# A change to a kernel

A Trainium2 kernel in raw Bass. Each change is traced through the code before it is run; then its result is given, and at the end why.

## The inputs

The reference program's inputs, by name, type and shape:

~~~text
x: float32 [1, 128, 256]
ctx_768: float32 [1, 12544, 192]
L0_xattn_Wq: float32 [256, 256]
L0_xattn_bq: float32 [256]
L0_xattn_Wk: float32 [192, 256]
L0_xattn_bk: float32 [256]
L0_xattn_Wv: float32 [192, 256]
L0_xattn_bv: float32 [256]
L0_xattn_W1: float32 [256, 512]
L0_xattn_b1: float32 [512]
L0_xattn_W2: float32 [512, 256]
L0_xattn_b2: float32 [256]
L0_attn_c_attn_w: float32 [256, 768]
L0_attn_c_attn_b: float32 [768]
L0_attn_c_proj_w: float32 [256, 256]
L0_attn_c_proj_b: float32 [256]
L0_ffn_Wg: float32 [256, 8]
L0_ffn_bg: float32 [8]
L0_ffn_W1: float32 [8, 256, 1024]
L0_ffn_b1: float32 [8, 1024]
L0_ffn_W2: float32 [8, 1024, 256]
L0_ffn_b2: float32 [8, 256]
L1_xattn_Wq: float32 [256, 1024]
L1_xattn_Wk: float32 [192, 1024]
L1_xattn_Wv: float32 [192, 1024]
L1_xattn_Wo: float32 [1024, 256]
L1_xattn_bo: float32 [256]
L1_attn_W: float32 [256, 256]
L1_ffn_router_kernel_DE: float32 [256, 8]
L1_ffn_kernel_gating_EDF: float32 [8, 256, 512]
L1_ffn_kernel_up_EDF: float32 [8, 256, 512]
L1_ffn_kernel_down_EFD: float32 [8, 512, 256]
~~~

## The kernel

This version passes the check below. Parts that the changes do not touch are left out, as marked.

~~~python
from contextlib import ExitStack
import numpy as np
import concourse.bass as bass
from concourse import mybir
F32 = mybir.dt.float32
F16 = mybir.dt.float16
ALU = mybir.AluOpType
ACT = mybir.ActivationFunctionType
AX = mybir.AxisListType
P = 128
EPS = 1e-5
H = 16
VS = 32.0
EXP_SHIFT = 8 * 0.6931471805599453
VS16 = float(np.array([VS, VS], np.float16).view(np.float32)[0])
class Settle:
    def __init__(self, engine, sem):
        self.engine, self.sem, self.n = engine, sem, 0
    def __call__(self, ins):
        self.n += 1
        ins.then_inc(self.sem, 1)
        self.engine.wait_ge(self.sem, self.n)
def bc(ap, axis, shape):
    return ap.unsqueeze(axis).to_broadcast(shape)
def by_rows(region, a, n):
    return region[:, 0:a * n].rearrange("p (a n) -> p a n", a=a)
def perceiver_kernel(nc, d, out):
    _, N_TOK, D = d["x"].shape
    _, M, C = d["ctx_768"].shape
    NE = d["L0_ffn_Wg"].shape[1]
# ... lines 31 to 33 left out
    NT = M // P
    CH = 7
    NCH = NT // CH
    assert NT % CH == 0
    CW = CH * C
    MAXC = 448
    MAXB = 2
    CLEN = CH * P
    assert CLEN == MAXB * MAXC
    CB = C - P
    NF, NF1 = F0 // P, F1 // P
    with ExitStack() as ctx:
        def sb(name, shape, dt):
            return ctx.enter_context(nc.sbuf_tensor(name, shape, dt))
        def sem(name):
            return ctx.enter_context(nc.semaphore(name))
# ... lines 50 to 68 left out
        W = sb("W", [P, 15680], F32)
# ... lines 70 to 83 left out
        ps = ctx.enter_context(nc.psum_tensor("ps", [P, 8, 512], F32))
        col_in = att[:, 0:P]
        bk_scaled = small[:, 234:236]
        def dram(name, shape, dt=F16):
            return nc.dram_tensor(name, shape, dt, kind="Internal").ap()
# ... lines 89 to 96 left out
        POOL_SPLITS = 4
        COLS_IN, TAIL_IN, GATE_IN = 6 * 16, 14 * 16, 16 * 16
        PROJ_IN = (3 * 16, 6 * 16)
        WV_IN = (2 * 16, 4 * 16)
        REST_IN = (3 * 16, 4 * 16)
        def exp0_in(e):
            return 32 * (e // 3 + 1)
        dve_own, pool_own = sem("dve_own"), sem("pool_own")
        constants, rows_blank, keys_const = sem("constants"), sem("rows_blank"), sem("keys_const")
        col_blank, ident16_made, cols_turned, cols_made = (
            sem(n) for n in ("col_blank", "ident16_made", "cols_turned", "cols_made"))
        ctx_hi_cast, ctx_split = sem("ctx_hi_cast"), sem("ctx_split")
        ab_turned, lo_turned = sem("ab_turned"), sem("lo_turned")
        hi_out, b_out, lo_out = (sem(n) for n in ("hi_out", "b_out", "lo_out"))
        ln_var, ln_rstd, ln_xn, ln_turned, ln_made = (
            sem(n) for n in ("ln_var", "ln_rstd", "ln_xn", "ln_turned", "ln_made"))
        q_projected, q_hi, q_low, q_placed = (sem(n) for n in ("q_projected", "q_hi", "q_low", "q_placed"))
        wk_scaled, wk_made, wv_made = sem("wk_scaled"), sem("wk_made"), sem("wv_made")
        max_scored, max_reduced, max_copied, max_merged, maxima_made, shift_made, shift_turned, rows_made = (
            sem(n) for n in ("max_scored", "max_reduced", "max_copied", "max_merged", "maxima_made", "shift_made",
                             "shift_turned", "rows_made"))
        keys_summed, keys_hi, keys_low = (sem(n) for n in ("keys_summed", "keys_hi", "keys_low"))
        values_summed, values_hi, values_made = (sem(n) for n in ("values_summed", "values_hi", "values_made"))
        values0_summed, values0_out = sem("values0_summed"), sem("values0_out")
        scored, exped, low_made, weighed, att_made = (
            sem(n) for n in ("scored", "exped", "low_made", "weighed", "att_made"))
        outT_made, outT_turned = sem("outT_made"), sem("outT_turned")
        tail_blank = sem("tail_blank")
        step_pe, step_act, step_dve = sem("step_pe"), sem("step_act"), sem("step_dve")
        gate_in, gate_exped, gate_made, gate_pr = (sem(n) for n in ("gate_in", "gate_exped", "gate_made", "gate_pr"))
        x_made = sem("x_made")
        hid_summed, hid_made, hid_act, exp_summed, exp_added = (
            sem(n) for n in ("hid_summed", "hid_made", "hid_act", "exp_summed", "exp_added"))
        CL, row = {}, 0
        for name, n in (("L0_xattn_bq", 2), ("L0_xattn_bk", 2), ("L0_xattn_bv", 2), ("L0_xattn_b1", 4),
                        ("L0_attn_c_attn_b", 4), ("L0_ffn_b1", NE * F0 // P)):
            CL[name] = row
            row += n
        BR = {name: n for n, name in enumerate(("L0_xattn_b2", "L0_attn_c_attn_b", "L0_attn_c_proj_b",
                                                "L1_xattn_bo", "L0_ffn_bg"))}
        def col(name, i):
            return cols[:, CL[name] + i:CL[name] + i + 1]
        def row_select(name):
            return ident[0:8, BR[name]:BR[name] + 1].to_broadcast([8, P])
        class XA:
            pass
        L0, L1 = XA(), XA()
        L0.n, L0.dh, L0.hp, L0.inner = 0, 16, 8, 256
        L0.wq, L0.wk, L0.wv = W[:, 0:512], W[:, 512:1024], W[:, 1024:1536]
        L0.wk16 = wv16[:, :, 256:512]
# ... lines 147 to 149 left out
        L0.dram = dram("keys0_hi", (256, M)), dram("keys0_low", (256, M))
        L0.every, L0.shift_rows = 8, slice(96, 128)
        L1.n, L1.dh, L1.hp, L1.inner = 1, 64, 2, 1024
        L1.wq, L1.wk = W[:, 0:2048], W[:, 2048:4096]
        L1.wv, L1.wo = stage[:, 0:2048], stage[:, 2048:4096]
        L1.wk16 = spare.rearrange("p (a n) -> p a n", a=4)
        L1.running = W[:, 7168:14336].bitcast(F16).rearrange("p (h k) -> p h k", h=H)
        L1.k_parts = ([p16_flat[:, n * CLEN:(n + 1) * CLEN] for n in range(4)]
                      + [W[:, 14784 + 448 * n:14784 + 448 * (n + 1)].bitcast(F16) for n in range(2)])
        L1.copied = [r.bitcast(F16) for r in (att[:, 0:448], att[:, 448:896], W[:, 14336:14784])]
        L1.dram = dram("keys1_hi", (1024, M)), dram("keys1_low", (1024, M))
        L1.every, L1.shift_rows = 4, slice(64, 96)
        for L in (L0, L1):
            L.nI = L.inner // P
            L.nB = NCH * L.nI
        L0.k0, L1.k0 = 0, L0.nB
        L0.gw, L1.gw = 256, 512
        L1.vw, L1.per_bank = 2 * L1.dh + 2, 3
        QUERIES = (1, 2)
        W1_OFF, W2_OFF, CA_OFF = 7616, 8640, 9664
        def wview(off, a, b):
            return W[:, off:off + a * b].rearrange("p (a b) -> p a b", a=a)
        def v_tile(n):
            w = 8 * L1.vw
            return v16[:, n % 2 * w:(n % 2 + 1) * w].rearrange("p (h c) -> p h c", h=8)
# ... lines 175 to 180 left out
        def turns_of(L):
            turns = [("ab", 0, 0), ("lo", 0, 0)] if L is L0 else []
            turns.append(("keys", 0, 0))
            for b in range(L.nB):
# ... lines 185 to 195 left out
        TURNS = (turns_of(L0), turns_of(L1))
        def is_direct(L, c, h):
            return (h + c) % L.every == 1
        N_RED, N_COP, N_MRG, PREV = {}, {}, {}, {}
        for L in (L0, L1):
            for c in range(NCH):
                for h in range(H):
                    begun = any((L.n, k, h) in N_COP for k in range(c))
                    if is_direct(L, c, h):
                        N_RED[L.n, c, h] = len(N_RED) + 1
                    else:
                        N_COP[L.n, c, h] = len(N_COP) + 1
                        if begun:
                            N_MRG[L.n, c, h] = len(N_MRG) + 1
                            PREV[L.n, c, h] = max(k for k in range(c) if (L.n, k, h) in N_COP)
        def n_max(L, c, h):
            return (L.n * NCH + c) * H + h + 1
        def k_part(L, b, part):
            return L.k_parts[2 * ((L.k0 + b) % 3) + part]
        def part_stores(L, c):
            last = L.k0 + (c + 1) * L.nI - 1
            return [16 * ((last - n) // 3 + 1) for n in range(3)]
# ... lines 218 to 222 left out
                return [(hi_out, n + 1), (b_out, n + 1)]
            if kind == "lo":
                return [(lo_out, n + 1)]
            if kind == "keys":
                return [(keys_low, L.k0 + n + 1)]
            if kind == "values":
                return [(values0_out, 2 * n + h + 1)]
            if is_direct(L, n, h):
                return [(max_reduced, N_RED[L.n, n, h])]
            return [(max_copied, N_COP[L.n, n, h])]
        KW0 = [r.bitcast(F16).rearrange("p (s k) -> p s k", s=8) for r in (stage[:, 0:3584], W[:, 1536:5120])]
        p_whole = [p16_flat.bitcast(F32), W[:, 5568:7616]]
        VW0 = L0.dh + 1
        VT0, VROW = H * VW0, CH * H * VW0 + 16
        VPARTS = ((0, 4), (4, CH))
        v_out = spare.bitcast(F32)
        v_in = [W[:, 11200 + n * VROW:11200 + (n + 1) * VROW] for n in range(2)]
        values_dram = dram("values0", (NCH, P, VROW), F32)
        O0_BANK, T0_BANK = 6, 7
        KW1 = [[W[:, o:o + 3584].bitcast(F16).rearrange("p (h k) -> p h k", h=8) for o in (7168 * n, 7168 * n + 3584)]
               for n in range(2)]
        V1_BANK, O1_BANK = 4, 5
        def n_scored1(g, t, j):
            return 2 * NT + (g * NT + t) * 2 + j + 1
        def out_cols(h):
            o = (h % L1.per_bank) * L1.vw
            return ps[:, O1_BANK + h // L1.per_bank, o:o + L1.vw]
        def p_split(part, b, j):
            o = (2 * part + b) * 1024 + j * 512
            return p16_flat[:, o:o + 512]
        EXPERT0 = (stage[:, 0:4096], W[:, 11200:15296], W[:, 0:4096])
        halves = [t[:, n * (M // 2):(n + 1) * (M // 2)].bitcast(F32) for n in range(2) for t in (ctxT_a_hi, ctxT_a_lo, ctxT_b)]
        EXPERT1 = [r[:, 0:3072] for r in halves] + [W[:, 0:3072], W[:, 3072:6144]]
        wa, wr = by_rows(W[:, 14336:14848], 2, D), by_rows(W[:, 14848:14864], 2, NE)
        sa_attT = scratch[:, 0:2 * P].rearrange("p (a q) -> p a q", a=2)
        ff_hT = scratch[:, 256:256 + 4 * P].rearrange("p (a q) -> p a q", a=4)
        qkT = scratch[:, 0:512].rearrange("p (a q) -> p a q", a=4)
        v_tok = scratch[:, 512:768]
        sa_spread = scratch[:, 768:768 + 2048].rearrange("p (h q) -> p h q", h=H)
        sa_probT = scratch[:, 768:768 + 2048].rearrange("p (h q) -> p h q", h=H)
        sa_prob = scratch[:, 2816:2816 + 2048].rearrange("p (h q) -> p h q", h=H)
        wT = scratch[0:8, 4480:4480 + P]
        hT2 = [scratch[:, 1024 * n:1024 * (n + 1)].rearrange("p (f q) -> p f q", f=NF) for n in range(2)]
# ... lines 266 to 274 left out
        D_AT, D_HID, D_SPREAD, D_CENTRED, D_PT, D_ATT, D_VCEN, D_VROWS = range(1, 9)
        def sync(sp):
            def load_blocks(s, region, src):
                a, n = src.shape[0] // P, src.shape[1]
                sp.dma_start(by_rows(region, a, n), src.rearrange("(a p) n -> p a n", p=P)).then_inc(s, 16)
            def load_split(s, region, src):
                n = src.shape[1]
                sp.dma_start(region[:, 0:n], src[0:P, :]).then_inc(s, 16)
                sp.dma_start(region[0:CB, n:2 * n], src[P:C, :]).then_inc(s, 16)
            ctx_dram = d["ctx_768"][0].rearrange("(p t) c -> p (t c)", p=P)
            def load_chunk(c):
                if c >= 3:
                    sp.wait_ge(ctx_hi_cast, c - 2)
                    sp.wait_ge(ctx_split, c - 2)
                sp.dma_start(ctx32[c % 3], ctx_dram[:, c * CW:(c + 1) * CW]).then_inc(ld_ctx[c % 3], 16)
            def store_keys(L, b):
                c, i = b // L.nI, b % L.nI
                n = L.k0 + b
                rows, ks = slice(i * P, (i + 1) * P), slice(c * CLEN, (c + 1) * CLEN)
                sp.wait_ge(keys_hi, n + 1)
                sp.dma_start(L.dram[0][rows, ks], k_part(L, b, 0)).then_inc(st_hi[n % 3], 16)
                sp.wait_ge(keys_low, n + 1)
                sp.dma_start(L.dram[1][rows, ks], k_part(L, b, 1)).then_inc(st_low[n % 3], 16)
            def wait_stores(L, c):
                for n, value in enumerate(part_stores(L, c)):
                    sp.wait_ge(st_hi[n], value)
                    sp.wait_ge(st_low[n], value)
            def load_keys0(c):
                wait_stores(L0, c)
                if c >= 2:
                    sp.wait_ge(scored, 2 * (c - 1) * CH)
                for r, part in enumerate((0, 1, 0)):
                    src = L0.dram[part][:, c * CLEN:(c + 1) * CLEN].rearrange("(s p) k -> p s k", p=32)
                    sp.dma_start(KW0[c % 2][32 * r:32 * (r + 1), :, :], src).then_inc(ld_keys[c % 2], 16)
            def store_values(c):
                for u, (a, b) in enumerate(VPARTS):
                    own = slice(a * VT0, b * VT0 if u == 0 else VROW)
                    sp.wait_ge(values0_out, 2 * c + u + 1)
                    sp.dma_start(values_dram[c, :, own], v_out[:, own]).then_inc(st_val[u], 16)
            def load_values0(c):
                for u in range(2):
                    sp.wait_ge(st_val[u], 16 * (c + 1))
                if c >= 2:
                    sp.wait_ge(weighed, (c - 1) * CH)
                sp.dma_start(v_in[c % 2], values_dram[c]).then_inc(ld_val[c % 2], 16)
            def load_keys1(n):
                g, c = n // NCH, n % NCH
                wait_stores(L1, c)
                if n >= 2:
                    sp.wait_ge(scored, n_scored1((n - 2) // NCH, ((n - 2) % NCH + 1) * CH - 1, 1))
                both, hi = KW1[n % 2]
                ks, rows = slice(c * CLEN, (c + 1) * CLEN), slice(g * 512, (g + 1) * 512)
                for dst, part in ((both[0:64, :, :], 0), (both[64:P, :, :], 1), (hi[0:64, :, :], 0)):
                    src = L1.dram[part][rows, ks].rearrange("(h p) k -> p h k", p=64)
                    sp.dma_start(dst, src).then_inc(ld_keys[n % 2], 16)
# ... lines 330 to 371 left out
            def load_expert0(e):
                region = EXPERT0[e % 3]
                load_blocks(ld_exp[e % 3], region[:, 0:2048], d["L0_ffn_W1"][e])
                load_blocks(ld_exp[e % 3], region[:, 2048:4096], d["L0_ffn_W2"][e])
            for c in range(2, NCH):
                load_keys0(c)
                load_values0(c)
            sp.wait_ge(scored, 2 * NT)
            load_expert0(0)
            load_expert0(2)
            sp.wait_ge(weighed, NT)
            load_expert0(1)
            for e in range(1, NE + 1):
# ... lines 385 to 395 left out
            def load_expert1(e):
                region = EXPERT1[e]
                load_blocks(ld_exp1[e], region[:, 0:1024], d["L1_ffn_kernel_gating_EDF"][e])
                load_blocks(ld_exp1[e], region[:, 1024:2048], d["L1_ffn_kernel_up_EDF"][e])
                load_blocks(ld_exp1[e], region[:, 2048:3072], d["L1_ffn_kernel_down_EFD"][e])
# ... lines 401 to 413 left out
            for n in range(2, 2 * NCH):
                load_keys1(n)
                if n == NCH + NCH // 2 + 2:
                    sp.wait_ge(values_summed, NT + NT // 2)
                    for e in range(3):
                        load_expert1(e)
            sp.wait_ge(scored, n_scored1(1, (NCH - 1) * CH - 1, 1))
            for e in (6, 7):
                load_expert1(e)
            sp.wait_ge(values_summed, 2 * NT)
            for e in (3, 4, 5):
                load_expert1(e)
# ... lines 426 to 430 left out
            def rsqrt_var(k):
                rstd = small[:, 8:9]
                pool.wait_ge(ln_var, k + 1)
                pool.tensor_tensor(rstd, rstd, minus_half[:, :], ALU.pow).then_inc(ln_rstd, 1)
            def split_weights16(w, dst, n):
                top, rest = w[:, 0:n], w[0:CB, n:2 * n]
                settle(pool.tensor_scalar(top, top, VS, None, ALU.mult))
                settle(pool.tensor_copy(dst[:, 0, :], top))
                settle(pool.tensor_tensor(dst[:, 1, :], top, dst[:, 0, :], ALU.subtract))
                settle(pool.tensor_scalar(rest, rest, VS, None, ALU.mult))
                settle(pool.tensor_copy(dst[0:CB, 2, :], rest))
                settle(pool.tensor_tensor(dst[0:CB, 3, :], rest, dst[0:CB, 2, :], ALU.subtract))
                return pool.tensor_copy(dst[CB:P, 2, :], rest)
# ... lines 444 to 537 left out
        def tensor(pe):
            def mm(out_, lhsT, rhs, start, stop, **kw):
                return pe.matmul(out_, lhsT, rhs, start=start, stop=stop, **kw)
            def turn_xn(k, bank):
                pe.wait_ge(ln_xn, k + 1)
                pe.transpose(ps[:, bank, 0:P], xn[:, 0:P], ident[:, :])
                pe.transpose(ps[:, bank, P:2 * P], xn[:, P:2 * P], ident[:, :]).then_inc(ln_turned, 1)
            def project_q(L):
                wq = by_rows(L.wq, 2, L.inner)
                pe.wait_ge(ld_w, PROJ_IN[L.n])
                pe.wait_ge(ln_made, 1 if L is L0 else 4)
                for i in range(L.nI):
                    o = ps[:, 7, i * P:(i + 1) * P] if L is L0 else ps[:, 6 + i // 4, i % 4 * P:(i % 4 + 1) * P]
                    for a in range(2):
                        ins = mm(o, wq[:, a, i * P:(i + 1) * P], xnT[:, a, :], a == 0, a == 1)
                    if L is L0 or i == L.nI - 1:
                        ins.then_inc(q_projected, 1)
            def turn_ab(c, slot):
                c16 = ctx16[c % 4]
                hi, b = (ps[:, 2 * slot + n, :].bitcast(F16) for n in range(2))
                pe.wait_ge(ctx_split, c + 1)
                for t in range(CH):
                    pe.transpose(hi[:, t * P:(t + 1) * P], c16[:, t, 0:P], ident16[:, :])
                for t in range(CH):
                    s = slice(t * P, (t + 1) * P)
                    pe.transpose(b[0:CB, s], c16[:, t, P:C], ident16[:, :])
                    ins = pe.transpose(b[CB:P, s], c16[:, t, C + P:2 * C], ident16[:, :])
                ins.then_inc(ab_turned, 1)
            def turn_lo(c, slot):
                lo = ps[:, 2 * slot, :].bitcast(F16)
                for t in range(CH):
                    ins = pe.transpose(lo[:, t * P:(t + 1) * P], ctx16[c % 4][:, t, C:C + P], ident16[:, :])
                ins.then_inc(lo_turned, 1)
# ... lines 571 to 587 left out
            def score_maxima(L, c, h, slot):
                b = c * L.nI + h // L.hp
                pe.wait_ge(keys_hi, L.k0 + b + 1)
                hs = slice(h * P, (h + 1) * P)
                for n in range(MAXB):
                    ins = mm(ps[:, 2 * slot + n, 0:MAXC], q_max[:, hs],
                             k_part(L, b, 0)[:, n * MAXC:(n + 1) * MAXC], True, True)
                ins.then_inc(max_scored, 1)
            def value_products(o, ks, vs):
                mm(o, ctxT_a_hi[:, ks], wv16[:, 0, vs], True, False)
                mm(o, ctxT_a_hi[:, ks], wv16[:, 1, vs], False, False)
                mm(o, ctxT_a_lo[:, ks], wv16[:, 0, vs], False, False)
                mm(o, ctxT_b[:, ks], wv16[:, 2, vs], False, False)
                return mm(o, ctxT_b[:, ks], wv16[:, 3, vs], False, True)
            def values0(c, u, slot):
                pe.wait_ge(wv_made, 1)
                a, b = VPARTS[u]
                for t in range(a, b):
                    k = c * CH + t
                    ins = value_products(ps[:, 2 * slot + (t - a) // 2, (t - a) % 2 * L0.gw:((t - a) % 2 + 1) * L0.gw],
                                         slice(k * P, (k + 1) * P), slice(0, L0.gw))
                ins.then_inc(values0_summed, 1)
            def first_pass(L):
                for i, (kind, n, h) in enumerate(TURNS[L.n]):
                    for left in turn_left(L, i - 4):
                        pe.wait_ge(*left)
                    if i == 3:
                        pe.wait_ge(q_low, 4) if L is L1 else pe.wait_ge(q_hi, 2)
                    if kind == "ab":
                        turn_ab(n, i % 4)
# ... lines 618 to 624 left out
                    elif kind == "values":
                        values0(n, h, i % 4)
                    else:
                        if n == 0:
                            pe.wait_ge(q_hi, h // L.hp + 1 if L is L0 else 4)
                        score_maxima(L, n, h, i % 4)
                pe.wait_ge(shift_made, L.n + 1)
                bank = O0_BANK if L is L0 else O1_BANK
                mm(ps[L.shift_rows, bank, 0:P], shift_pair, ident[:, :], True, True).then_inc(shift_turned, 1)
            def score0(t, j):
                n, c = 2 * t + j, t // CH
                bank = n % 3 * 2
                if n >= 3:
                    pe.wait_ge(exped, n - 2)
                if t % CH == 0 and j == 0:
                    pe.wait_ge(ld_keys[c % 2], 48 * (c // 2 + 1))
                own = slice(t % CH * P, (t % CH + 1) * P)
                for i in range(4):
                    s = 4 * j + i
                    ins = mm(ps[:, bank + i // 2, i % 2 * 256:(i % 2 + 1) * 256], KW0[c % 2][:, s, own],
                             q_one[:, s * 256:(s + 1) * 256], True, True)
                ins.then_inc(scored, 1)
            def weigh0(t):
                c = t // CH
                pe.wait_ge(exped, 2 * t + 2)
                if t % CH == 0:
                    pe.wait_ge(ld_val[c % 2], 16 * (c // 2 + 1))
                for k in range(4):
                    for i in range(4):
                        h = 4 * k + i
                        v0 = t % CH * VT0 + h * VW0
                        ins = mm(ps[32 * i:32 * (i + 1), O0_BANK, k * P:(k + 1) * P], v_in[c % 2][:, v0:v0 + 32],
                                 p_whole[t % 2][:, h * P:(h + 1) * P], t == 0 and k == 0, t == NT - 1,
                                 skip_group_check=True)
                ins.then_inc(weighed, 1)
            def attend0():
                first_pass(L0)
                pe.wait_ge(keys_const, 1)
                pe.wait_ge(q_placed, 1)
                pe.wait_ge(rows_made, 1)
                for t in range(NT + 1):
                    if t < NT:
                        for j in range(2):
                            score0(t, j)
                    if t:
                        weigh0(t - 1)
                pe.wait_ge(outT_made, 1)
                for k in range(4):
                    ins = pe.transpose(ps[:, T0_BANK, k * P:(k + 1) * P], att[:, 512 + k * P:512 + (k + 1) * P],
                                       ident[:, :])
                ins.then_inc(outT_turned, 1)
            def score1(g, t, j):
                i, n = (g * NT + t) * 2 + j, g * NCH + t // CH
                bank = i % 4
                if i >= 4:
                    pe.wait_ge(low_made, i - 3)
                if t % CH == 0 and j == 0:
                    pe.wait_ge(ld_keys[n % 2], 48 * (NCH // 2) + 48 * (n // 2 + 1))
                own = slice(t % CH * P, (t % CH + 1) * P)
                both, hi = KW1[n % 2]
                for k in range(4):
                    hh = 4 * j + k
                    qs = slice((8 * g + hh) * P, (8 * g + hh + 1) * P)
                    o = ps[:, bank, k * P:(k + 1) * P]
                    mm(o, both[:, hh, own], q_one[:, qs], True, False)
                    ins = mm(o, hi[:, hh, own], q_two[:, qs], False, True)
                ins.then_inc(scored, 1)
            def weigh1(g, t):
                i, b = g * NT + t, t % 2
                pe.wait_ge(exped, n_scored1(g, t, 1))
                pe.wait_ge(values_made, i + 1)
                pe.wait_ge(low_made, 2 * i + 2)
                if t == 0 and g:
                    pe.wait_ge(att_made, 2)
                v4 = v_tile(i)
                kw = dict(skip_group_check=True)
                for h in range(8):
                    o = out_cols(h)
                    hh = slice(h % 4 * P, (h % 4 + 1) * P)
                    mm(o, p_split(0, b, h // 4)[:, hh], v4[:, h, :], t == 0 and h % L1.per_bank == 0, False, **kw)
                    ins = mm(o[:, 0:L1.dh + 2], p_split(1, b, h // 4)[:, hh], v4[:, h, 0:L1.dh + 2], False,
                             t == NT - 1, **kw)
                ins.then_inc(weighed, 1)
            def attend1():
                first_pass(L1)
                pe.wait_ge(wv_made, 2)
                pe.wait_ge(keys_const, 3)
                for g in range(2):
                    for t in range(NT + 1):
                        if t < NT:
                            if g or t:
                                pe.wait_ge(values_made, g * NT + t)
                            value_products(ps[:, V1_BANK, 0:L1.gw], slice(t * P, (t + 1) * P),
                                           slice(g * L1.gw, (g + 1) * L1.gw)).then_inc(values_summed, 1)
                            if g == 0 and t == 0:
                                pe.wait_ge(q_placed, 2)
                                pe.wait_ge(rows_made, 2)
                            for j in range(2):
                                score1(g, t, j)
                        if t:
                            weigh1(g, t - 1)
            pe.wait_ge(constants, 1)
            pe.wait_ge(ld_bias, COLS_IN)
            pe.transpose(ps[:, 7, 0:P], col_in, ident[:, :]).then_inc(cols_turned, 1)
            pe.wait_ge(cols_made, 1)
            pe.wait_ge(ident16_made, 1)
            attend0()
            pe.wait_ge(att_made, 1)
            pe.wait_ge(ld_bias, TAIL_IN)
            pe.wait_ge(ld_w2, REST_IN[0])
            for i in range(2):
                ins = pe.transpose(ps[:, 0, i * P:(i + 1) * P], att[:, i * P:(i + 1) * P], ident[:, :])
            ins.then_inc(step_pe, 1)
            pe.wait_ge(step_dve, D_AT)
# ... lines 739 to 804 left out
            def down0(e):
                b = e % 2
                w2 = by_rows(EXPERT0[e % 3][:, 2048:4096], NF, D)
                pe.wait_ge(hid_made, 2 * (e + 1))
                if e >= 2:
                    pe.wait_ge(exp_added, e - 1)
                for f in range(NF):
                    ins = mm(ps[:, 6 + b, 0:D], hT2[b][:, f, :], w2[:, f, :], f == 0, f == NF - 1)
                ins.then_inc(exp_summed, 1)
# ... lines 814 to 851 left out
            def hidden1(e):
                b = e % 2
                region = EXPERT1[e]
                pe.wait_ge(ld_exp1[e], 48)
                if e >= 2:
                    pe.wait_ge(hid_made, 2 * NE + e - 1)
                for o, w in ((ps[:, 2 + 2 * b, :], by_rows(region[:, 0:1024], 2, F1)),
                             (ps[:, 3 + 2 * b, :], by_rows(region[:, 1024:2048], 2, F1))):
                    for f in range(NF1):
                        for a in range(2):
                            ins = mm(o[:, f * P:(f + 1) * P], w[:, a, f * P:(f + 1) * P], xnT[:, a, :], a == 0, a == 1)
                    ins.then_inc(hid_summed, 1)
            def down1(e):
                b = e % 2
                wdn = by_rows(EXPERT1[e][:, 2048:3072], NF1, D)
                pe.wait_ge(hid_made, 2 * NE + e + 1)
                if e >= 2:
                    pe.wait_ge(exp_added, NE + e - 1)
                for f in range(NF1):
                    ins = mm(ps[:, 6 + b, 0:D], fuse[b][:, f, :], wdn[:, f, :], f == 0, f == NF1 - 1)
                ins.then_inc(exp_summed, 1)
# ... lines 873 to 877 left out
        def scalar(act):
            def exp(out_, in_, scale=1.0):
                return act.activation(out_, in_, ACT.Exp, scale=scale)
            def copy_xnT(k, bank):
                act.wait_ge(ln_turned, k + 1)
                act.copy(xnT[:, :, :], ps[:, bank, 0:2 * P].rearrange("p (a b) -> p a b", a=2)).then_inc(ln_made, 1)
            def cast_chunk(c):
                act.wait_ge(ld_ctx[c % 3], 16 * (c // 3 + 1))
                if c >= 4:
                    act.wait_ge(lo_turned, c - 3)
                act.copy(ctx16[c % 4][:, :, 0:C],
                         ctx32[c % 3].rearrange("p (t c) -> p t c", t=CH)).then_inc(ctx_hi_cast, 1)
            def keys_out(L, b, slot):
# ... lines 891 to 897 left out
                if L is L0:
                    i = b % L.nI
                    ins = act.activation(dst, src, ACT.Identity, bias=bk_scaled[:, i:i + 1])
                else:
                    ins = act.copy(dst, src)
                ins.then_inc(keys_hi, 1)
            def copy_maxima(L, c, h, slot):
                src = ps[:, 2 * slot:2 * slot + 2, 0:MAXC]
                act.wait_ge(max_scored, n_max(L, c, h))
                if m := N_MRG.get((L.n, c, h)):
                    if m > 3:
                        act.wait_ge(max_merged, m - 3)
                    dst = L.copied[m % 3]
                else:
                    dst = L.running[:, h, :]
                act.copy(dst.rearrange("p (n k) -> p n k", n=MAXB), src).then_inc(max_copied, 1)
            def first_pass(L):
                for i, (kind, n, h) in enumerate(TURNS[L.n]):
                    if kind == "ab":
                        if n + 2 < NCH:
                            cast_chunk(n + 2)
                        act.wait_ge(ab_turned, n + 1)
                        act.copy(ctxT_a_hi[:, n * CLEN:(n + 1) * CLEN],
                                 ps[:, i % 4 * 2, :].bitcast(F16)[:, 0:CLEN]).then_inc(hi_out, 1)
                    elif kind == "keys":
                        keys_out(L, n, i % 4)
                    elif kind == "max" and not is_direct(L, n, h):
                        copy_maxima(L, n, h, i % 4)
            def attend0():
                first_pass(L0)
                for t in range(NT):
                    for j in range(2):
                        n = 2 * t + j
                        act.wait_ge(scored, n + 1)
                        if t >= 2:
                            act.wait_ge(weighed, t - 1)
                        exp(p_whole[t % 2][:, j * 1024:(j + 1) * 1024].rearrange("p (b k) -> p b k", b=2),
                            ps[:, n % 3 * 2:n % 3 * 2 + 2, :], 1.0 / VS).then_inc(exped, 1)
            def attend1():
                first_pass(L1)
                for n, value in enumerate(part_stores(L1, NCH - 1)):
                    act.wait_ge(st_hi[n], value)
                    act.wait_ge(st_low[n], value)
                for g in range(2):
                    for t in range(NT):
                        i = g * NT + t
                        for j in range(2):
                            bank = (2 * i + j) % 4
                            act.wait_ge(scored, n_scored1(g, t, j))
                            if i >= 2:
                                act.wait_ge(weighed, NT + i - 1)
                            exp(p_split(0, t % 2, j), ps[:, bank, :], 1.0 / VS)
                            exp(ps[:, bank, :], ps[:, bank, :], 1.0 / VS).then_inc(exped, 1)
            def copy_attT(n, dst, bank, value):
                nb = -(-n // 4)
                w = min(n, 4) * P
                act.wait_ge(step_pe, value)
                return act.copy(dst.rearrange("p (b i) q -> p b (i q)", b=nb), ps[:, bank:bank + nb, 0:w])
            def gate(k, second):
                act.wait_ge(gate_pr, 1 if k == 0 else 2)
                exp(g_pr, g_pr).then_inc(gate_exped, 1)
                if second:
                    act.wait_ge(gate_pr, 3)
                    exp(g_pr, g_pr).then_inc(gate_exped, 1)
            act.wait_ge(cols_turned, 1)
            act.copy(cols[:, :], ps[:, 7, 0:P]).then_inc(cols_made, 1)
            cast_chunk(0)
            cast_chunk(1)
            copy_xnT(0, 6)
            attend0()
            copy_xnT(1, 0)
            act.wait_ge(step_pe, PE_V)
            act.copy(v_tok, ps[:, 2, 0:D]).then_inc(step_act, 1)
            act.wait_ge(step_dve, D_CENTRED)
            exp(sa_prob, sa_prob).then_inc(step_act, 1)
            act.wait_ge(step_pe, PE_PT)
            act.copy(sa_probT[:, 0:8, :].rearrange("p (b j) q -> p b (j q)", b=2), ps[:, 0:2, :]).then_inc(step_act, 1)
            copy_attT(2, sa_attT, 5, PE_AT2).then_inc(step_act, 1)
            copy_xnT(2, 0)
            gate(0, False)
            act.wait_ge(step_pe, PE_WT)
            act.copy(wT, ps[0:8, 2, 0:P]).then_inc(step_act, 1)
            def gelu0(e):
                b = e % 2
                for k in range(NF // 4):
                    act.wait_ge(hid_summed, 2 * e + k + 1)
                    if e >= 2:
                        act.wait_ge(exp_summed, e - 1)
                    for j in range(4):
                        f = 4 * k + j
                        ins = act.activation(hT2[b][:, f, :], ps[:, 2 + 2 * b + k, j * P:(j + 1) * P],
                                             ACT.Gelu_apprx_tanh, bias=col("L0_ffn_b1", e * NF + f))
                    ins.then_inc(hid_made, 1)
# ... lines 991 to 994 left out
            wk_b = L1.wk[0:CB, 1024:2048]
            act.activation(L1.wk16[:, 0, :], L1.wk[:, 0:1024], ACT.Copy, scale=VS)
            act.activation(L1.wk16[0:CB, 2, :], wk_b, ACT.Copy, scale=VS)
            act.activation(L1.wk16[CB:P, 2, :], wk_b, ACT.Copy, scale=VS).then_inc(wk_scaled, 1)
            copy_xnT(3, 6)
            act.wait_ge(q_projected, 3)
# ... lines 1001 to 1003 left out
            for j in range(2):
                rows = slice(64 * j, 64 * (j + 1))
                act.activation(by_head[rows, :, :, j, :], q4[rows], ACT.Copy, scale=0.125).then_inc(q_hi, 1)
            attend1()
            copy_attT(8, attT1, 1, PE_AT3).then_inc(step_act, 1)
            copy_xnT(4, 0)
            act.wait_ge(step_dve, D_VCEN)
            exp(prob, prob).then_inc(step_act, 1)
            act.wait_ge(step_pe, PE_VT)
            act.copy(probT, ps[:, 2, 0:P])
            act.copy(va_rows, ps[0:1, 2, P:4 * P]).then_inc(step_act, 1)
            copy_xnT(5, 0)
            gate(1, True)
# ... lines 1017 to 1022 left out
        def vector(dve):
            settle = Settle(dve, dve_own)
            def ts(out_, a, s1, s2, op0, op1=None):
                if op1 is None:
                    return dve.tensor_scalar(out_, a, s1, None, op0)
                return dve.tensor_scalar(out_, a, s1, s2, op0, op1)
            def tt(out_, a, b, op):
                return dve.tensor_tensor(out_, a, b, op)
            def layernorm(k):
                stats, mv, rstd = small[:, 0:6], small[:, 6:8], small[:, 8:9]
                settle(dve.bn_stats(stats, x[:, :]))
                settle(dve.bn_aggr(mv, stats))
                ts(rstd, mv[:, 1:2], EPS, None, ALU.add).then_inc(ln_var, 1)
                dve.wait_ge(ln_rstd, k + 1)
                ts(xn[:, :], x[:, :], mv[:, 0:1], rstd, ALU.subtract, ALU.mult).then_inc(ln_xn, 1)
            def residual(bank, value, n):
                dve.wait_ge(step_pe, value)
                tt(x[:, :], ps[:, bank, 0:D], x[:, :], ALU.add).then_inc(x_made, 1)
                dve.wait_ge(x_made, n)
            def split_chunk(c):
                whole = ctx32[c % 3].rearrange("p (t c) -> p t c", t=CH)
                dve.wait_ge(ld_ctx[c % 3], 16 * (c // 3 + 1))
                dve.wait_ge(ctx_hi_cast, c + 1)
                tt(ctx16[c % 4][:, :, C:2 * C], whole, ctx16[c % 4][:, :, 0:C], ALU.subtract).then_inc(ctx_split, 1)
            def keys_low_out(L, b, slot):
                n = L.k0 + b
# ... lines 1049 to 1053 left out
                if L is L0:
                    i = b % L.nI
                    ins = dve.scalar_tensor_tensor(out=low, in0=src, scalar=bk_scaled[:, i:i + 1], in1=hi,
                                                   op0=ALU.add, op1=ALU.subtract)
                else:
                    ins = tt(low, src, hi, ALU.subtract)
                ins.then_inc(keys_low, 1)
            def merge(L, c, h):
                m = N_MRG[L.n, c, h]
                dve.wait_ge(max_copied, N_COP[L.n, c, h])
                if before := N_MRG.get((L.n, PREV[L.n, c, h], h)):
                    dve.wait_ge(max_merged, before)
                tt(L.running[:, h, :], L.running[:, h, :], L.copied[m % 3], ALU.max).then_inc(max_merged, 1)
            def first_pass(L):
                turns = TURNS[L.n]
                settle(dve.memset(mpart, -3e38))
                for i in range(len(turns) + 2):
                    kind, n, h = turns[i] if i < len(turns) else ("end", 0, 0)
                    if kind == "ab":
                        if n + 2 < POOL_SPLITS:
# ... lines 1074 to 1097 left out
                for _ in range(4):
                    w //= 2
                    settle(tt(L.running[:, :, 0:w], L.running[:, :, 0:w], L.running[:, :, w:2 * w], ALU.max))
                dve.tensor_reduce(mpart[:, :, 4], L.running[:, :, 0:w], AX.X, ALU.max).then_inc(maxima_made, 1)
                dve.wait_ge(maxima_made, L.n + 1)
                settle(dve.tensor_reduce(mx_all, mpart, AX.X, ALU.max))
                settle(ts(mx_all, mx_all, -1.0 / VS, EXP_SHIFT, ALU.mult, ALU.add))
                settle(dve.tensor_copy(shift_hi, mx_all))
                dve.tensor_copy(shift_pair[:, 0:H], shift_hi)
                tt(shift_pair[:, H:2 * H], mx_all, shift_hi, ALU.subtract).then_inc(shift_made, 1)
                rows, bank = L.shift_rows, O0_BANK if L is L0 else O1_BANK
                dve.wait_ge(shift_turned, L.n + 1)
                dve.wait_ge(rows_blank, 2 * L.n + 1)
                tt((q_one if L is L0 else q_two)[rows, :].rearrange("p (h q) -> p h q", h=H),
                   bc(ps[rows, bank, 0:P], 1, [32, H, P]), bc(by16[rows, :], 2, [32, H, P]), ALU.mult).then_inc(rows_made, 1)
            def place_q0():
                dve.wait_ge(q_projected, 2)
                for g in range(2):
                    settle(ts(qT[:, g, :], ps[:, 7, g * P:(g + 1) * P], col("L0_xattn_bq", g), 0.25, ALU.add, ALU.mult))
                    settle(dve.tensor_copy(q_part[:, g, :], qT[:, g, :]))
                    tt(q_rest[:, g, :], qT[:, g, :], q_part[:, g, :], ALU.subtract)
                    tt(q_max[:, g * 1024:(g + 1) * 1024].rearrange("p (h q) -> p h q", h=8),
                       bc(q_part[:, g, :], 1, [P, 8, P]), bc(head16[:, :], 2, [P, 8, P]), ALU.mult).then_inc(q_hi, 1)
            def values0_copy(c, u, slot):
                a, b = VPARTS[u]
                src = ps[:, 2 * slot:2 * slot + 2, :].rearrange("p b (h c) -> p (b h) c", c=L0.dh)
                dst = v_out[:, a * VT0:b * VT0].rearrange("p (h c) -> p h c", c=VW0)
                dve.wait_ge(values0_summed, 2 * c + u + 1)
                if c:
                    dve.wait_ge(st_val[u], 16 * c)
                dve.tensor_copy(dst[:, :, 0:L0.dh], src[:, 0:(b - a) * H, :]).then_inc(values0_out, 1)
            def split_values1(i):
                v4 = v_tile(i)
                vp = ps[:, V1_BANK, 0:L1.gw].rearrange("p (h c) -> p h c", h=8)
                dve.wait_ge(values_summed, i + 1)
                if i >= 2:
                    dve.wait_ge(weighed, NT + i - 1)
                dve.tensor_copy(v4[:, :, 0:L1.dh], vp).then_inc(values_hi, 1)
                dve.wait_ge(values_hi, i + 1)
                tt(v4[:, :, L1.dh + 2:L1.vw], vp, v4[:, :, 0:L1.dh], ALU.subtract).then_inc(values_made, 1)
            def normalise0():
                dve.wait_ge(weighed, NT)
                dve.tensor_copy(att[:, 512:1024], ps[:, O0_BANK, :]).then_inc(outT_made, 1)
                dve.wait_ge(outT_turned, 1)
                o = ps[:, T0_BANK, :].rearrange("p (h c) -> p h c", h=H)
                inv = small[:, 16:32]
                settle(ts(inv, o[:, :, L0.dh], VS, None, ALU.mult))
                settle(dve.reciprocal(inv, inv))
                tt(att[:, 0:D].rearrange("p (h c) -> p h c", h=H), o[:, :, 0:L0.dh], bc(inv, 2, [P, H, L0.dh]),
                   ALU.mult).then_inc(att_made, 1)
            def normalise1(g):
                dh, vw, gw, per = L1.dh, L1.vw, L1.gw, L1.per_bank
                inv = small[:, 224:232]
                dve.wait_ge(weighed, NT + (g + 1) * NT)
                for h0 in range(0, 8, per):
                    nh = min(per, 8 - h0)
                    o = ps[:, O1_BANK + h0 // per, 0:nh * vw].rearrange("p (h c) -> p h c", h=nh)
                    a = att[:, g * gw + h0 * dh:g * gw + (h0 + nh) * dh].rearrange("p (h c) -> p h c", h=nh)
                    i = inv[:, h0:h0 + nh]
                    ts(i, o[:, :, dh], VS, None, ALU.mult)
                    settle(dve.tensor_copy(a, o[:, :, 0:dh]))
                    dve.reciprocal(i, i)
                    settle(tt(a, o[:, :, dh + 2:vw], a, ALU.add))
                    ins = tt(a, a, bc(i, 2, [P, nh, dh]), ALU.mult)
                ins.then_inc(att_made, 1)
                dve.wait_ge(att_made, g + 2)
            def attend0():
                first_pass(L0)
                dve.memset(bias_rows, 0.0).then_inc(tail_blank, 1)
                normalise0()
            def attend1():
                first_pass(L1)
                for g in range(2):
                    for t in range(NT):
                        i = g * NT + t
                        split_values1(i)
                        for j in range(2):
                            dve.wait_ge(exped, n_scored1(g, t, j))
                            tt(p_split(1, t % 2, j), ps[:, (2 * i + j) % 4, :], p_split(0, t % 2, j),
                               ALU.subtract).then_inc(low_made, 1)
                    normalise1(g)
            def gate(k, bank, second):
                mxe, tot, rank = small[:, 256:257], small[:, 257:258], small[:, 264:272]
                grid, eq = small[:, 272:336], small[:, 336:400]
                g3, q3 = (t.rearrange("p (e j) -> p e j", e=NE) for t in (grid, eq))
                logits = ps[:, bank, 0:NE]
                dve.wait_ge(gate_in, k + 1)
                settle(dve.tensor_reduce(mxe, logits, AX.X, ALU.max))
                ts(g_pr, logits, mxe, None, ALU.subtract).then_inc(gate_pr, 1)
                dve.wait_ge(gate_exped, k + 1)
                settle(dve.tensor_reduce(tot, g_pr, AX.X, ALU.add))
                settle(dve.reciprocal(tot, tot))
                settle(ts(g_pr, g_pr, tot, None, ALU.mult))
                pj, pe_ = bc(g_pr, 1, [P, NE, NE]), bc(g_pr, 2, [P, NE, NE])
                tt(g3, pj, pe_, ALU.is_gt)
                settle(tt(q3, pj, pe_, ALU.is_equal))
                settle(tt(q3, q3, lower[:, :, :], ALU.mult))
                settle(tt(g3, g3, q3, ALU.add))
                settle(dve.tensor_reduce(rank, g3, AX.X, ALU.add))
                last = ts(rank, rank, 1.5, None, ALU.is_lt)
                if second:
                    settle(dve.tensor_reduce(mxe, g_pr, AX.X, ALU.max))
                    ts(g_pr, g_pr, mxe, None, ALU.subtract).then_inc(gate_pr, 1)
                    dve.wait_ge(gate_exped, 3)
                else:
                    settle(last)
                settle(tt(g_w, g_pr, rank, ALU.mult))
                settle(dve.tensor_reduce(tot, g_w, AX.X, ALU.add))
                if not second:
                    settle(ts(tot, tot, 1e-6, None, ALU.add))
                settle(dve.reciprocal(tot, tot))
                ts(g_w, g_w, tot, None, ALU.mult).then_inc(gate_made, 1)
                dve.wait_ge(gate_made, k + 1)
            def add_expert(e, first):
                b = e % 2
                dve.wait_ge(exp_summed, first + e + 1)
                dve.scalar_tensor_tensor(out=x[:, :], in0=ps[:, 6 + b, 0:D], scalar=g_w[:, e:e + 1], in1=x[:, :],
                                         op0=ALU.mult, op1=ALU.add).then_inc(exp_added, 1)
                dve.wait_ge(exp_added, first + e + 1)
# ... lines 1217 to 1236 left out
            for n in range(4):
                ins = ts(qkT[:, n, :], ps[:, 1, n * P:(n + 1) * P], col("L0_attn_c_attn_b", n),
                         0.25 if n < 2 else 1.0, ALU.add, ALU.mult)
            settle(ins)
            for i in range(2):
                ins = tt(sa_spread[:, 8 * i:8 * i + 8, :], bc(qkT[:, i, :], 1, [P, 8, P]),
                         bc(head16[:, :], 2, [P, 8, P]), ALU.mult)
            ins.then_inc(step_dve, 1)
# ... lines 1245 to 1248 left out
            settle(dve.tensor_reduce(mx4, sch, AX.X, ALU.max))
            tt(sa_prob.rearrange("p (b j) q -> p b j q", b=4), sch, bc(mx4, 3, [P, 4, 4, P]),
               ALU.subtract).then_inc(step_dve, 1)
            dve.wait_ge(step_act, A_EXP)
# ... lines 1253 to 1257 left out
            dve.wait_ge(step_pe, PE_AV)
            tt(att[:, 0:D].rearrange("p (h d) -> p h d", h=H), ps[:, 4, 0:D].rearrange("p (h d) -> p h d", h=H),
               bc(tot, 2, [P, H, 16]), ALU.mult).then_inc(step_dve, 1)
            residual(6, PE_PR, 2)
# ... lines 1262 to 1307 left out
            for e in range(NE):
# ... lines 1309 to 1311 left out
                if e >= 2:
                    dve.wait_ge(exp_summed, NE + e - 1)
                tt(fuse[b].rearrange("p f q -> p (f q)"), ps[:, 3 + 2 * b, :], sig[b], ALU.mult).then_inc(hid_made, 1)
                if e:
                    add_expert(e - 1, NE)
# ... lines 1317 to 1323 left out
_OUTS = [((1, 128, 256), "float32")]
def kernel(**inputs):
# ... lines 1326 to 1331 left out
    for name in inputs:
        a = _np.ascontiguousarray(inputs[name])
        arrays[f"in_{name}_dram"] = a
        args[name] = nc.dram_tensor(f"in_{name}_dram", a.shape, _mybir.dt.from_np(a.dtype), kind="ExternalInput").ap()
    shape, dtype = _OUTS[0]
    out = nc.dram_tensor("out_0_dram", shape, _mybir.dt.from_np(_np.dtype(dtype)), kind="ExternalOutput").ap()
# ... lines 1338 to 1341 left out
~~~

## The check

Each version is built for the chip and then run in the instruction-level simulator with its race detector on. The run must end, and the outputs must be finite and agree with the reference within bounds. A version can fail by a data race, a semaphore race, a deadlock, NaN or inf, wrong values, a read of memory that it has not written, or a refusal by the build. The simulator fills memory that was never written with NaN and refuses most reads of bytes that still belong to an earlier tile.

## Change 1, to the kernel above

~~~diff
--- before.py
+++ after.py
@@ -116,7 +116,8 @@
             sem(n) for n in ("max_scored", "max_reduced", "max_copied", "max_merged", "maxima_made", "shift_made",
                              "shift_turned", "rows_made"))
         keys_summed, keys_hi, keys_low = (sem(n) for n in ("keys_summed", "keys_hi", "keys_low"))
-        values_summed, values_hi, values_made = (sem(n) for n in ("values_summed", "values_hi", "values_made"))
+        values_summed, values_hi, values_hi_act, values_made = (
+            sem(n) for n in ("values_summed", "values_hi", "values_hi_act", "values_made"))
         values0_summed, values0_out = sem("values0_summed"), sem("values0_out")
         scored, exped, low_made, weighed, att_made = (
             sem(n) for n in ("scored", "exped", "low_made", "weighed", "att_made"))
@@ -241,7 +242,11 @@
         O0_BANK, T0_BANK = 6, 7
         KW1 = [[W[:, o:o + 3584].bitcast(F16).rearrange("p (h k) -> p h k", h=8) for o in (7168 * n, 7168 * n + 3584)]
                for n in range(2)]
-        V1_BANK, O1_BANK = 4, 5
+        O1_BANK = 5
+        def s_bank(i):
+            return ps[:, i % 3, :]
+        def v_bank(i):
+            return ps[:, 3 + i % 2, 0:L1.gw]
         def n_scored1(g, t, j):
             return 2 * NT + (g * NT + t) * 2 + j + 1
         def out_cols(h):
@@ -675,9 +680,8 @@
                 ins.then_inc(outT_turned, 1)
             def score1(g, t, j):
                 i, n = (g * NT + t) * 2 + j, g * NCH + t // CH
-                bank = i % 4
-                if i >= 4:
-                    pe.wait_ge(low_made, i - 3)
+                if i >= 3:
+                    pe.wait_ge(low_made, i - 2)
                 if t % CH == 0 and j == 0:
                     pe.wait_ge(ld_keys[n % 2], 48 * (NCH // 2) + 48 * (n // 2 + 1))
                 own = slice(t % CH * P, (t % CH + 1) * P)
@@ -685,7 +689,7 @@
                 for k in range(4):
                     hh = 4 * j + k
                     qs = slice((8 * g + hh) * P, (8 * g + hh + 1) * P)
-                    o = ps[:, bank, k * P:(k + 1) * P]
+                    o = s_bank(i)[:, k * P:(k + 1) * P]
                     mm(o, both[:, hh, own], q_one[:, qs], True, False)
                     ins = mm(o, hi[:, hh, own], q_two[:, qs], False, True)
                 ins.then_inc(scored, 1)
@@ -712,9 +716,10 @@
                 for g in range(2):
                     for t in range(NT + 1):
                         if t < NT:
-                            if g or t:
-                                pe.wait_ge(values_made, g * NT + t)
-                            value_products(ps[:, V1_BANK, 0:L1.gw], slice(t * P, (t + 1) * P),
+                            i = g * NT + t
+                            if i >= 2:
+                                pe.wait_ge(values_made, i - 1)
+                            value_products(v_bank(i), slice(t * P, (t + 1) * P),
                                            slice(g * L1.gw, (g + 1) * L1.gw)).then_inc(values_summed, 1)
                             if g == 0 and t == 0:
                                 pe.wait_ge(q_placed, 2)
@@ -941,13 +946,19 @@
                 for g in range(2):
                     for t in range(NT):
                         i = g * NT + t
+                        if i % 2:
+                            act.wait_ge(values_summed, i + 1)
+                            if i >= 2:
+                                act.wait_ge(weighed, NT + i - 1)
+                            act.copy(v_tile(i)[:, :, 0:L1.dh],
+                                     v_bank(i).rearrange("p (h c) -> p h c", h=8)).then_inc(values_hi_act, 1)
                         for j in range(2):
-                            bank = (2 * i + j) % 4
+                            bank = s_bank(2 * i + j)
                             act.wait_ge(scored, n_scored1(g, t, j))
                             if i >= 2:
                                 act.wait_ge(weighed, NT + i - 1)
-                            exp(p_split(0, t % 2, j), ps[:, bank, :], 1.0 / VS)
-                            exp(ps[:, bank, :], ps[:, bank, :], 1.0 / VS).then_inc(exped, 1)
+                            exp(p_split(0, t % 2, j), bank, 1.0 / VS)
+                            exp(bank, bank, 1.0 / VS).then_inc(exped, 1)
             def copy_attT(n, dst, bank, value):
                 nb = -(-n // 4)
                 w = min(n, 4) * P
@@ -1128,12 +1139,15 @@
                 dve.tensor_copy(dst[:, :, 0:L0.dh], src[:, 0:(b - a) * H, :]).then_inc(values0_out, 1)
             def split_values1(i):
                 v4 = v_tile(i)
-                vp = ps[:, V1_BANK, 0:L1.gw].rearrange("p (h c) -> p h c", h=8)
-                dve.wait_ge(values_summed, i + 1)
-                if i >= 2:
-                    dve.wait_ge(weighed, NT + i - 1)
-                dve.tensor_copy(v4[:, :, 0:L1.dh], vp).then_inc(values_hi, 1)
-                dve.wait_ge(values_hi, i + 1)
+                vp = v_bank(i).rearrange("p (h c) -> p h c", h=8)
+                if i % 2 == 0:
+                    dve.wait_ge(values_summed, i + 1)
+                    if i >= 2:
+                        dve.wait_ge(weighed, NT + i - 1)
+                    dve.tensor_copy(v4[:, :, 0:L1.dh], vp).then_inc(values_hi, 1)
+                    dve.wait_ge(values_hi, i // 2 + 1)
+                else:
+                    dve.wait_ge(values_hi_act, i // 2 + 1)
                 tt(v4[:, :, L1.dh + 2:L1.vw], vp, v4[:, :, 0:L1.dh], ALU.subtract).then_inc(values_made, 1)
             def normalise0():
                 dve.wait_ge(weighed, NT)
@@ -1173,7 +1187,7 @@
                         split_values1(i)
                         for j in range(2):
                             dve.wait_ge(exped, n_scored1(g, t, j))
-                            tt(p_split(1, t % 2, j), ps[:, (2 * i + j) % 4, :], p_split(0, t % 2, j),
+                            tt(p_split(1, t % 2, j), s_bank(2 * i + j), p_split(0, t % 2, j),
                                ALU.subtract).then_inc(low_made, 1)
                     normalise1(g)
             def gate(k, bank, second):
~~~

### Trace

1. The hunks, in order.
 - Semaphore hunk: adds `values_hi_act` beside `values_summed`, `values_hi`, `values_made`.
 - Bank hunk: `V1_BANK, O1_BANK = 4, 5` becomes `O1_BANK = 5`, with `s_bank(i)` = banks 0..2 and `v_bank(i)` = banks 3..4, columns 0:512.
 - `score1`: three banks in place of four; the wait becomes `low_made >= i - 2` for i >= 3.
 - PE `attend1`: `values_made >= i - 1` for i >= 2; output `v_bank(i)`.
 - ACT `attend1`: for odd i, a copy of PSUM to `v_tile(i)` raising `values_hi_act`; score banks through `s_bank`.
 - `split_values1`: even i copies on DVE, odd i waits for ACT; the subtract stays on DVE.
 - DVE `attend1`: reads `s_bank(2 * i + j)`.

2. Names. Does any printed line still use `V1_BANK`? Its printed uses were in PE `attend1` and `split_values1`, both replaced. The partly left out functions could hold another; that is not guessed at. `out_cols` and `normalise1` use `O1_BANK`, still 5. In PE `attend1`, `i` is a new local; `score1` has its own. In ACT, `bank` becomes an AP, used only in the two exps. `s_bank` and `v_bank` are defined in the enclosing scope and `L1` exists there. Closed.

3. Banks. O1 occupies 5 + h // 3 for h 0..7, so banks 5, 6, 7. vw = 130, three per bank = 390 columns, within 512. Scores 0..2, values 3..4, outputs 5..7: all eight disjoint. One value product group is 512 fp32 wide, one bank exactly.

4. First use after `first_pass(L1)`. Slots there are pairs of banks 0..7. Which readers of banks 3 and 4 could still be running when PE writes `v_bank(0)` (bank 3)? At the end of `first_pass(L1)` PE waits `shift_made >= 2`. DVE raises that after `maxima_made`, which follows the fold of `L.running`, merged from every copied part. The fold's opening is in left-out lines. The last direct reductions are on DVE, earlier in its queue; their completion is needed by `mpart`, reduced after a wait on `maxima_made`. ACT's copies are needed by merges. Key reads in those slots: PE's `score_maxima` waits on `keys_hi`, and later turns pass through `turn_left`, waiting on `keys_low` for slot reuse. With many max turns (16 per chunk) after the last keys, all slots turn over. So every first-pass read of banks 3 and 4 is before `shift_made` completes, as far as the printed dependencies show. The old code wrote bank 4 and bank 0 at this point; bank 3 was reached at score i = 3 with no `low_made` wait, in effect no wait beyond the order of the same queue. The new use of bank 3 is earlier by little and rests on the same `shift_made`.

 `shift_turned` writes bank 5 rows 64:96, read by DVE before `rows_made`; PE waits `rows_made >= 2` before scores, and `weigh1` follows. Unchanged.

5. Score ring. Score i uses bank i % 3. i = 3 waits `low_made >= 1`: DVE's subtract of score 0 has finished, and it waited `exped` for the same score, raised by the second exp, on the ACT queue after the first. `low_made` counts DVE subtracts in queue order. i = 4 waits 2; i = 2·2·NT − 1 waits its own index − 2. Between g = 0 and g = 1, i runs on, as do ACT's and DVE's `2 * i + j`. Closed.

6. Value ring. Value i uses bank 3 + i % 2; i = 2 waits `values_made >= 1`, the subtract of value 0. That subtract follows the even copy through `values_hi`. i = 3 waits 2: the subtract of value 1 waited `values_hi_act >= 1`, so the ACT copy has finished too. Last i = 2·NT − 1 waits 2·NT − 2. Closed. `values_summed` is used elsewhere: the sync waits `NT + NT // 2` and `2 * NT` count completed matmuls still; in-order PE makes them mean the same reads of `ctxT`.

7. Counts. Even i: `values_hi` before i is i/2, after it i//2 + 1. i = 0 → 1, i = 2 → 2, correct. Odd i: i = 1 → 1, i = 3 → 2. `values_hi` is not raised in other printed code for layer 0, where `values0_out` serves. NT parity: i = g·NT + t is continuous, so an odd NT would do these counts no harm.

8. `v_tile` slots. v_tile(i) = slot i % 2. The ACT write for i = 3 waits `weighed >= NT + 2`: layer 1's weigh 0 and 1 complete (NT were from layer 0). Weigh 1 is the reader of slot 1. For i = 1, no wait; who used slot 1 of `v16` earlier? The columns 64:66 are constants, made in gpsimd. The ACT copy writes 0:64 only, the subtract 66:130. Could `v16` alias a buffer ACT writes into while something reads it? In the old code DVE wrote slot 1 after `values_summed >= 2`. ACT now waits the same count; PE waits `wv_made >= 2` and `keys_const >= 3` before it, so those pool writes are transitively ordered. PE also passed `rows_made >= 2` before value 1, so DVE's first-pass reads are ordered as well. Closed.
 DVE's subtract for odd i writes columns 66:130 without its own `weighed` wait, but `values_hi_act >= i // 2 + 1` comes from an ACT copy issued after `weighed >= NT + i - 1`. Ordered transitively.

9. Deadlock. PE order: V0, S0, S1, V1, S2, S3, W0, V2, S4, S5, W1. ACT for t = 1: waits V1, copies, then S2, S3. S3 waits `low_made >= 1`, from DVE at t = 0: needs exp 0. S4 waits `low_made >= 2`, S5 waits 3: DVE subtract for score 2, t = 1, after `split_values1(1)`, which needs ACT's copy of 1, needing V1 only. V2 waits `values_made >= 1`. W0 waits `low_made >= 2`, `values_made >= 1`. At t = 3 ACT waits V3 and `weighed >= NT + 2` (W1). PE issues W1 after S4, S5, then V3 after it, waiting `values_made >= 2`. S6 waits `low_made >= 4`, given by t = 1. No cycle. ACT needs W1, which PE reaches before V3.
 At the turn, W(1, 0) waits `att_made >= 2`, given by `normalise1(0)`, after DVE's last t of g = 0. PE before it: V(NT), S, V(NT + 1), S(2NT + 3), whose `low_made >= 2NT + 1` is the subtract of score 2NT, in g = 1. DVE reaches that after `normalise1(0)`, which needs W(NT − 1), issued before V(NT) at t = NT of g = 0. Closed.

10. Collisions and operands. ACT writing SBUF fp16 from fp32 PSUM is legal; `v4` is 3-D [P, 8, 64], matching the source. The ACT copy and DVE subtract on one bank are ordered by `values_hi_act`. PE writing bank 3 while ACT or DVE reads bank 4 is different banks. ACT copy rounds fp32 to fp16 like the DVE copy, and the subtract takes the residual of whatever was written, so values hold.

11. Regions of sync: `load_expert1` and keys loads wait on `scored` and `values_summed`. The `scored` waits for buffer reuse concern PE reads, whose meaning is unchanged. One further semaphore: the printed count of names is under the 256 on the core, of which some are reserved, with loads left out.

12. Forecast. No fault follows from the printed lines. The riskiest new access is the ACT copy into `v_tile(i)` for odd i, closed by `act.wait_ge(weighed, NT + i - 1)` and, towards DVE, `dve.wait_ge(values_hi_act, i // 2 + 1)`. The remaining doubt is the left-out slot turnover before bank 3's first write. A pass is expected.

Verdict before the run: it passes the check (chance of passing: 87 in 100).

### Result

The version passed the check. It also gave the right result on a Trainium2 chip.

## Why change 1 passed

A near version failed with a semaphore race:

~~~text
SemaphoreRace: Activation (I-20131) increments semaphore 172:values_hi from 1 to 2 and is not ordered after DVE (I-23924)'s wait for it >= 1, which can be met by DVE (I-23922) (incremented it to 1) and also by this update: on hardware the wait may pass after either.
~~~

From that version to this one:

~~~diff
--- before.py
+++ after.py
@@ -952,5 +952,5 @@
                                 act.wait_ge(weighed, NT + i - 1)
                             act.copy(v_tile(i)[:, :, 0:L1.dh],
-                                     v_bank(i).rearrange("p (h c) -> p h c", h=8)).then_inc(values_hi, 1)
+                                     v_bank(i).rearrange("p (h c) -> p h c", h=8)).then_inc(values_hi_act, 1)
                         for j in range(2):
                             bank = s_bank(2 * i + j)
~~~

The easiest place to break was the completion count of the value copies, now made by two engines. DVE copies even `i` and waits `dve.wait_ge(values_hi, i // 2 + 1)`; ACT copies odd `i` and DVE waits `dve.wait_ge(values_hi_act, i // 2 + 1)`. Each semaphore has one incrementing engine, so its count names one copy.

In the near version ACT's copy ended in `.then_inc(values_hi, 1)`. The message shows ACT raising `values_hi` from 1 to 2, unordered with DVE's wait for at least 1, which DVE's own copy was meant to satisfy. ACT's copy of value 1 waits only for `values_summed`, and PE issues that product without waiting for value 0's copy, since `values_made` is awaited only from `i >= 2`. ACT's increment could therefore land first, and DVE's subtract could read `v4[:, :, 0:L1.dh]` before its own copy had finished. The rule comes from the message: a wait must not be satisfiable by an increment that is ordered neither after the wait nor after the increments that it counts.

The value banks hold through `pe.wait_ge(values_made, i - 1)`: the subtract behind `values_made` follows whichever copy read that bank. The score banks hold through `pe.wait_ge(low_made, i - 2)`.

The trace in hindsight. The forecast was right. Step 7 recounted both semaphores (`values_hi` 1, 2 for i = 0, 2; `values_hi_act` 1, 2 for i = 1, 3), and step 10 named `values_hi_act` as the order between copy and subtract. Step 7 looked for another raiser of `values_hi` only in the code for layer 0; neither step said that an increment which a wait does not count, but which can also meet it, must be ordered after the wait or after the increments that it counts, which is the point of the near failure.

Step 4's "ACT's copies are needed by merges" leaves out how this holds for each head's first copied part: it goes straight to `L.running`, gets no `N_MRG` entry of its own, and is read there by that head's first merge. Its "many max turns (16 per chunk) after the last keys" is not shown: in layer 1 a chunk's keys come in `L.nI` = 8 blocks of `L.hp` = 2 heads, and the order of the turns is in left-out lines. Step 4 also rests on left-out lines of `first_pass` and `turn_left`; the pass settles, for the simulator, the doubt about bank 3's first write.

To carry over. When work counted by one semaphore is divided between two engines, check that every wait can be met only by the increments it means; give each engine its own count where nothing orders their increments and a wait counts only some of them.
